# Transformer layer with causal attention and a block-quantised linear layer

A Trainium2 kernel in raw Bass, and a series of changes to it. Each change is traced through the code, then its result is given.

Each engine walks the same list of slots: slot p issues the score matmuls of attention step p, the units that find row maxima for later steps, the value matmuls of earlier steps, and items such as projections and transposes. Scores go to dedicated PSUM banks and are exponentiated by the scalar engine into one of four `probs` buffers. Later keys in diagonal blocks are zeroed on the Pool engine, and the value matmuls accumulate in `acc_bank`. Units and items share a ring of PSUM banks; `USES` records which engine empties each use, and `emptied` makes the tensor engine wait for the use one ring length back. Counting semaphores such as `unit_used`, `scalar_emptied`, `vector_emptied`, `probs_ready` and `values_done` order the engines.

## The inputs

The reference program's inputs, by name, type and shape:

~~~text
L0_attn_x: float32 [4, 2048, 256]
L0_attn_Wq: float32 [256, 256]
L0_attn_Wk: float32 [256, 256]
L0_attn_Wv: float32 [256, 256]
L0_attn_Wo: float32 [256, 256]
L0_attn_bo: float32 [256]
L0_ffn_weight: float32 [256, 256]
L0_ffn_bias: float32 [256]
~~~

## The kernel

This version passes the check below. Parts that the changes do not touch are left out, as marked.

~~~python
import concourse.bass as bass
from concourse import mybir
from contextlib import ExitStack
F32 = mybir.dt.float32
BF16 = mybir.dt.bfloat16
I32 = mybir.dt.int32
ALU = mybir.AluOpType
ACT = mybir.ActivationFunctionType
AX = mybir.AxisListType
P = 128
B, C, E = 4, 2048, 256
H, D = 16, 16
HG = 4
NG = B * H // HG
CHUNK = 512
NCH = B * C // CHUNK
TILES = CHUNK // P
QC = C // CHUNK
KB = C // P
EH = E // P
LEVELS = 3
ROWS = 6 * D
VW = D + 1
SCALE = 1.0 / float(E) ** 0.5
EPS = 1e-5
MASKED = -1e38
BLOCK = 32
FP6_MAX = 7.5
MIN_SCALE = 1e-30
ROUND = 1.5 * 2.0 ** 20
EXPONENT = 0x7F800000
def key_blocks(qc):
    diagonal, full = [TILES * qc + j for j in range(TILES)], list(range(TILES * qc))
    mixed = []
    for kb in diagonal:
        mixed += [kb] + full[:1]
        full = full[1:]
    return mixed + full
NK = NG * QC
QCS = [k % QC for k in range(NK)]
SIZES = [TILES * (qc + 1) for qc in QCS]
FIRSTS = [sum(SIZES[:k]) for k in range(NK)]
STEPS = [(k, kb) for k in range(NK) for kb in key_blocks(QCS[k])]
NS = len(STEPS)
DIAGONAL = [s for s, (k, kb) in enumerate(STEPS) if kb >= TILES * QCS[k]]
DIAGONAL_NO = {s: n for n, s in enumerate(DIAGONAL)}
GROUP_STEPS = NS // NG
NPROBS = 4
UNITS, UNIT_STEPS = [], []
for k in range(NK):
    for t in range(TILES * QCS[k], TILES * (QCS[k] + 1)):
        for c in range(QCS[k] + 1):
            j = t % TILES
# ... lines 54 to 56 left out
UNITS_DONE = [sum(1 for u in UNITS if u[0] <= k) for k in range(NK)]
def unit_width(n):
    k, t, c, first, heads = UNITS[n]
    return CHUNK if c < QCS[k] else (t % TILES + 1) * P
PRO = 19
MAX_LEAD = 21
SLOTS = range(-PRO, NS + 200)
def max_steps_until(p):
    if p < 0:
        return max(0, min(4, 2 * (p + PRO - 10))) + max(0, min(8, 2 * (p + PRO - 13)))
    if p < 7:
        return 12 + (p + 1) * 12 // 7
    if p < 20:
        return 24 + (p - 6) * 17 // 13
    return min(NS, p + MAX_LEAD)
UNITS_AT = {p: [n for m in range(max_steps_until(p - 1) if p > -PRO else 0, max_steps_until(p))
                for n in UNIT_STEPS[m]] for p in SLOTS}
MAX_DONE = [min(p for p in SLOTS if max_steps_until(p) >= FIRSTS[k] + SIZES[k]) for k in range(NK)]
AT, FILLED = {}, {}
def at(kind, p):
    return AT.get((kind, p), [])
def room(engine, p):
    busy = 0 <= p < NS
    if engine == "items":
        return 2.0 if busy else 5.0
    if engine == "vector":
        return (0.9 if UNITS_AT[p] else 2.6) if busy else 6.0
    return (1.6 if p - 1 in DIAGONAL_NO else 2.3) if busy else 6.0
def spend(engine, p, cost):
    FILLED[engine, p] = FILLED.get((engine, p), 0) + cost
def put(engine, p, cost, kind, *which):
    while FILLED.get((engine, p), 0) > 0 and FILLED[engine, p] + cost > room(engine, p):
        p += 1
    spend(engine, p, cost)
    AT.setdefault((kind, p), []).append(which)
    return p
def item(p, cost, *what):
    return put("items", p, cost, *what)
def vector(p, cost, *what):
    return put("vector", p, cost, *what)
def pool(p, cost, *what):
    return put("pool", p, cost, *what)
def sync(p, kind, *which):
    AT.setdefault((kind, p), []).append(which)
def early(n):
    return n < QC
def late(n):
    return n >= NCH - QC
def place_project(n, start):
    quick = early(n)
    gap = 0 if quick else 1
    sync(start, "load_x", n)
    p = vector(start + 1, 0.85, "stats", n, 0)
# ... lines 110 to 195 left out
PROJECTED = {}
for n in range(QC):
    PROJECTED[n] = place_project(n, -PRO + 3 * n)
OUT_AT, DONE_AT = {}, {}
for b in range(B):
# ... lines 201 to 205 left out
    for c in range(QC):
        n = QC * b + c
        k = (QC * (b + 1) - 1) * QC + c
        ready = FIRSTS[k] + SIZES[k] + 6
        free = DONE_AT[n - 1 if n <= NCH - QC else n - 2] + 1 if n else 0
        if late(n) and c == 1:
            free = OUT_AT[n - 1] + 4
        OUT_AT[n] = max(ready, free)
        DONE_AT[n] = place_output(n, OUT_AT[n])
for g in range(NG):
    for c in range(QC):
        p = max(GROUP_STEPS * (g - 1) + 2 + 3 * c, -PRO)
        n = QC * (g // QC) + c
        p = max(p, PROJECTED[n] + 1)
        sync(p, "load_rows", g, c)
        sync(max(p, GROUP_STEPS * (g - 1) + 5 + 3 * c), "load_values", g, c)
vector(-PRO + 4, 3.0, "weights", 0)
vector(-PRO + 6, 3.0, "weights", 1)
item(-PRO + 10, 0.5, "turn_weights")
SLOTS = range(-PRO, max(p for kind, p in AT) + 3)
SCORE_BANKS, ACC_BANK, RING_BANKS = [0, 1, 2], 3, [4, 5, 6, 7]
RING = len(RING_BANKS)
ITEM_KINDS = ("turn_max", "turn_acc", "turn_x", "project", "project_v", "turn_weights", "turn_ctx", "attend", "turn_xd",
              "feed")
BY_SCALAR = ("turn_x", "project", "project_v", "turn_max", "turn_ctx", "turn_xd")
def share(things, slot, slots):
    return things[slot * len(things) // slots:(slot + 1) * len(things) // slots]
USES = []
UNIT_USE, ITEM_USE, ITEM_NO = {}, {}, {}
n_scalar = n_vector = 0
for p in SLOTS:
    for n in UNITS_AT.get(p, []):
        UNIT_USE[n] = len(USES)
        USES.append(("unit", n + 1))
    for kind in ITEM_KINDS:
        for which in at(kind, p):
            what = (kind, *which)
            ITEM_USE[what] = len(USES)
            if kind in BY_SCALAR:
                n_scalar += 1
                ITEM_NO[what] = n_scalar
                USES.append(("scalar", n_scalar))
            else:
                n_vector += 1
                ITEM_NO[what] = n_vector
                USES.append(("vector", n_vector))
def out_set(n):
    return n % 2 if late(n) else 0
def before_in_set(n):
    same = [m for m in range(n) if out_set(m) == out_set(n)]
    return (same[-1] if same else None), len(same)
def layer_kernel(nc, x, wq, wk, wv, wo, bo, wf, bf, out):
    qk_scratch = nc.dram_tensor("qk_scratch", [2, LEVELS, E, B * C], BF16, kind="Internal").ap()
    v_scratch = nc.dram_tensor("v_scratch", [B, QC, H // HG, P, TILES * HG * VW], F32, kind="Internal").ap()
    ctx_scratch = nc.dram_tensor("ctx_scratch", [B, QC, H // HG, P, TILES * HG * D], F32, kind="Internal").ap()
    x_dram = x.rearrange("b (n j p) e -> (b n) p j e", p=P, j=TILES)
    out_dram = out.rearrange("b (n j p) e -> (b n) p j e", p=P, j=TILES)
    with ExitStack() as stack:
        def sbuf(name, shape, dt=F32):
            return stack.enter_context(nc.sbuf_tensor(name, [P] + shape, dt))
        def sem(name):
            return stack.enter_context(nc.semaphore(name))
        ident = sbuf("ident", [P])
        identb = sbuf("identb", [P], BF16)
        maskb = sbuf("maskb", [P], BF16)
        zerob = sbuf("zerob", [CHUNK], BF16)
        onesb = sbuf("onesb", [P], BF16)
        half_power = sbuf("half_power", [TILES])
        w_q = sbuf("w_q", [EH, E])
        w_k = sbuf("w_k", [EH, E])
        w_v = sbuf("w_v", [EH, E])
        w_o = sbuf("w_o", [EH, E])
        w_f = sbuf("w_f", [EH, E])
        w_fT = sbuf("w_fT", [EH, E])
        bias_in = [sbuf(f"bias_in{i}", [E]) for i in range(2)]
        bias_part = sbuf("bias_part", [LEVELS, E], BF16)
        bias_sum = sbuf("bias_sum", [E])
        bias_rows = [sbuf(f"bias_rows{i}", [E], BF16) for i in range(2)]
        k_rows = [sbuf(f"k_rows{u}", [HG, C], BF16) for u in range(2)]
        q_rows = [sbuf(f"q_rows{u}", [QC, HG, CHUNK], BF16) for u in range(2)]
        v_in = [sbuf(f"v_in{u}", [KB, HG * VW]) for u in range(2)]
        probs = [sbuf(f"probs{u}", [HG, CHUNK]) for u in range(NPROBS)]
        acc_sb = sbuf("acc_sb", [CHUNK])
        max_parts = [sbuf(f"max_parts{u}", [HG, TILES, QC]) for u in range(2)]
        neg_rest = [sbuf(f"neg_rest{u}", [HG * TILES]) for u in range(2)]
        neg_max = [sbuf(f"neg_max{u}", [LEVELS, HG * TILES], BF16) for u in range(2)]
# ... lines 292 to 301 left out
        def view(w, n):
            a = taken[0]
            taken[0] += n
            return shop[w][:, a:a + n]
# ... lines 306 to 319 left out
        NB = TILES * E // BLOCK
        HALF = TILES * E // 2
# ... lines 322 to 327 left out
        psum = stack.enter_context(nc.psum_tensor("psum", [P, 8, CHUNK], F32))
        bank = [psum[:, i, :] for i in range(8)]
        acc_bank = bank[ACC_BANK]
        def ring_bank(use):
            return bank[RING_BANKS[use % RING]]
        consts_ready = sem("consts_ready")
# ... lines 334 to 381 left out
        NW = 5
        N_WEIGHTS = NW * 16 + 2 * LEVELS * 16
        def wait(eng, semaphore, value):
            if value > 0:
                eng.wait_ge(semaphore, value)
        def emptied(eng, use):
            if use >= RING:
                by, count = USES[use - RING]
                if by == "unit":
                    eng.wait_ge(unit_used, count)
                elif by == "scalar":
                    eng.wait_ge(scalar_emptied, count)
                else:
                    eng.wait_ge(vector_emptied, count)
        K_STACK = ((0, 3, 0, 1), (3, 2, 0, 1), (5, 1, 0, 1))
        Q_STACK = ((0, 3, 0, 0), (3, 2, 1, 0), (5, 1, 2, 0))
        @block.sync
        def _(sp):
            def load_weights():
                for w_sb, w in ((w_q, wq), (w_k, wk), (w_v, wv), (w_o, wo), (w_f, wf)):
                    sp.dma_start(w_sb[:, :, :], w.rearrange("(e p) n -> p e n", p=P)).then_inc(weights_loaded, 16)
                for b_sb, b in zip(bias_in, (bo, bf)):
                    for l in range(LEVELS):
                        sp.dma_start(b_sb[l:l + 1, :], b.rearrange("(a n) -> a n", a=1)).then_inc(weights_loaded, 16)
            def load_x(n):
                v = n % 2
                if n >= 2:
                    sp.wait_ge(for_scalar, ITEM_NO["turn_x", n - 2, EH - 1])
                sp.dma_start(x_in[v], x_dram[n]).then_inc(x_loaded[v], 16)
            def store_qk(r):
                n, m = divmod(r, 4)
                sp.wait_ge(low_ready, r + 1)
                sp.dma_start(qk_scratch[m // 2, :, (m % 2) * P:(m % 2 + 1) * P, n * CHUNK:(n + 1) * CHUNK]
                             .rearrange("l p n -> p l n"), parts[r % 2]).then_inc(qk_stored[r % 2], 16)
            def store_v(n):
                v = n % 2
                sp.wait_ge(scalar_emptied, ITEM_NO["project_v", n, 1])
                sp.dma_start(v_scratch[n // QC, n % QC].rearrange("g p n -> p g n"),
                             v_out[v].rearrange("p g j h d -> p g (j h d)")).then_inc(v_stored[v], 16)
            def load_rows(g, c):
# ... lines 422 to 427 left out
                for which, rows, stack_ in ((0, q_rows, Q_STACK), (1, k_rows, K_STACK)):
                    for first, count, part, step in stack_:
                        for r in range(count):
                            src = qk_scratch[which, part + step * r, head_row:head_row + HG * D, tokens:tokens + CHUNK]
                            dst = rows[u][(first + r) * D:(first + r + 1) * D]
                            dst = dst[:, :, c * CHUNK:(c + 1) * CHUNK] if which else dst[:, c, :, :]
                            sp.dma_start(dst, src.rearrange("(h r) n -> r h n", h=HG)).then_inc(kq_loaded[u][c], 16)
            def load_values(g, c):
                u, n = g % 2, QC * (g // QC) + c
# ... lines 437 to 449 left out
            def store_ctx(k):
                g, qc = divmod(k, QC)
                sp.wait_ge(vector_emptied, ITEM_NO["turn_acc", k])
                sp.dma_start(ctx_scratch[g // QC, qc, g % QC],
                             ctx_out[k % 2][:, :, :, :].rearrange("p j h d -> p (j h d)")
                             ).then_inc(ctx_stored[k % 2], 16)
            def load_out(n):
# ... lines 457 to 467 left out
                for g in range(H // HG):
                    sp.dma_start(ctx_in[w][:, :, g * HG * D:(g + 1) * HG * D],
                                 ctx_scratch[b, c, g].rearrange("p (j n) -> p j n", j=TILES)
                                 ).then_inc(ctx_loaded[w], 16)
                wait(sp, y_stored[w], 16 * times)
                sp.dma_start(x_mid[w], x_dram[n]).then_inc(x_again[w], 16)
            def store_out(n):
                w = out_set(n)
                sp.wait_ge(vector_emptied, ITEM_NO["feed", n, 1])
                sp.dma_start(out_dram[n], x_mid[w]).then_inc(y_stored[w], 16)
# ... lines 478 to 491 left out
                    load_rows(g, c)
                for g, c in at("load_values", p):
                    load_values(g, c)
                for n, in at("store_out", p):
                    store_out(n)
                for n, in at("load_out", p):
                    load_out(n)
            for w in range(2):
                sp.wait_ge(y_stored[w], 16 * sum(1 for n in range(NCH) if out_set(n) == w))
        @block.gpsimd
        def _(pool):
            nc.gpsimd.memset(ident[:, :], 0.0)
            nc.gpsimd.memset(maskb[:, :], 0.0)
            nc.gpsimd.memset(half_power[:, :], -0.5)
            nc.gpsimd.memset(identb[:, :], 0.0).then_inc(const_step, 1)
            pool.wait_ge(const_step, 1)
            for m in (ident, identb):
                nc.gpsimd.affine_select(out=m[:, :], in_=m[:, :], compare_op=ALU.not_equal, fill=1.0, base=0,
                                        pattern=[[-1, P]], channel_multiplier=1)
            nc.gpsimd.affine_select(out=maskb[:, :], in_=maskb[:, :], compare_op=ALU.is_ge, fill=MASKED, base=0,
                                    pattern=[[-1, P]], channel_multiplier=1).then_inc(consts_ready, 1)
            pool.wait_ge(consts_ready, 1)
            links = [0]
            def link(instruction):
                links[0] += 1
                instruction.then_inc(pool_chain, 1)
                pool.wait_ge(pool_chain, links[0])
            def mask(s):
                k, kb = STEPS[s]
                j = kb - TILES * QCS[k]
                pool.wait_ge(probs_ready, (s + 1) * HG)
                tri = probs[s % NPROBS][:, :, j * P:(j + 1) * P]
                nc.gpsimd.affine_select(out=tri, in_=tri, compare_op=ALU.is_ge, fill=0.0, base=0,
                                        pattern=[[0, HG], [1, P]], channel_multiplier=-1).then_inc(probs_masked, 1)
            def inverse_deviation(inv, mom):
                link(nc.gpsimd.tensor_scalar(inv, mom, EPS, 1.0, ALU.add, ALU.mult))
                return nc.gpsimd.tensor_tensor(out=inv, in0=inv, in1=half_power[:, :], op=ALU.pow)
            def deviation(n):
                pool.wait_ge(moments_ready, n + 1)
                wait(pool, xn_ready, 2 * n)
                inverse_deviation(inv_dev[:, :], moments[:, :, 1]).then_inc(deviation_ready, 1)
            def normal(n, a):
                pool.wait_ge(deviation_ready, n + 1)
                for j in (2 * a, 2 * a + 1):
                    ins = nc.gpsimd.tensor_scalar(x_in[n % 2][:, j, :], x_in[n % 2][:, j, :], moments[:, j, 0:1],
                                                  inv_dev[:, j:j + 1], ALU.subtract, ALU.mult)
                ins.then_inc(xn_ready, 1)
            def split(r):
                v = r % 2
                pool.wait_ge(scalar_emptied, ITEM_NO["project", r // 4, r % 4])
                wait(pool, qk_stored[v], 16 * (r // 2))
                link(nc.gpsimd.tensor_copy(parts[v][:, 0, :], proj[v]))
                nc.gpsimd.tensor_tensor(out=proj[v], in0=proj[v], in1=parts[v][:, 0, :], op=ALU.subtract
                                        ).then_inc(rest_ready, 1)
            def split_low(r):
                v = r % 2
                pool.wait_ge(rest_ready, r + 1)
                link(nc.gpsimd.tensor_copy(parts[v][:, 1, :], proj[v]))
                nc.gpsimd.tensor_tensor(out=parts[v][:, 2, :], in0=proj[v], in1=parts[v][:, 1, :], op=ALU.subtract
                                        ).then_inc(low_ready, 1)
# ... lines 552 to 580 left out
            def blocks(t, a):
                return t[:, a * HALF:(a + 1) * HALF].rearrange("p (a b) -> p a b", b=BLOCK)
            def per_block(s, a):
                return s[:, a * NB // 2:(a + 1) * NB // 2, None].broadcast_to([P, NB // 2, BLOCK])
            def divide(n, a):
                w = out_set(n)
                pool.wait_ge(scale_ready, n + 1)
                nc.gpsimd.tensor_tensor(out=blocks(grid_in[w], a), in0=blocks(grid_in[w], a),
                                        in1=per_block(inv_scale[w], a), op=ALU.mult).then_inc(divided, 1)
            def half(t, a):
                return t[:, a * HALF:(a + 1) * HALF]
# ... lines 592 to 599 left out
            def odd_back(n, a):
                w = out_set(n)
                nc.gpsimd.tensor_tensor(out=half(odd_sum[w], a), in0=half(odd_sum[w], a), in1=half(shift_hi[w], a),
                                        op=ALU.subtract).then_inc(odd_ready, 1)
# ... lines 604 to 611 left out
            def even_back(n, a):
                w = out_set(n)
                nc.gpsimd.tensor_tensor(out=half(grid[w], a), in0=half(grid[w], a), in1=half(shift_lo[w], a),
                                        op=ALU.subtract).then_inc(even_ready, 1)
            def dequantise(n, a):
                w = out_set(n)
                pool.wait_ge(grid_ready, 2 * n + a + 1)
                nc.gpsimd.tensor_tensor(out=blocks(grid[w], a), in0=blocks(grid[w], a),
                                        in1=per_block(block_scale[w], a), op=ALU.mult).then_inc(xd_ready, 1)
            for u in range(2):
                nc.gpsimd.memset(k_rows[u][ROWS:ROWS + LEVELS, :, :], 1.0).then_inc(rows_of_ones, 1)
                pool.wait_ge(rows_of_ones, u + 1)
            for p in SLOTS:
# ... lines 625 to 650 left out
                for n, a in at("dequantise", p):
                    dequantise(n, a)
        @block.scalar
        def _(act):
            act.wait_ge(zeros_ready, 1)
            def probabilities(s, h):
                k, kb = STEPS[s]
                a = max(kb - TILES * QCS[k], 0) * P
                n = s * HG + h
                if h == 0:
                    wait(act, values_done, s - NPROBS + 1)
                act.wait_ge(scores_ready, n + 1)
                nc.scalar.activation(probs[s % NPROBS][:, h, a:CHUNK], bank[SCORE_BANKS[n % 3]][:, a:CHUNK], ACT.Exp,
                                     scale=SCALE).then_inc(probs_ready, 1)
            def copy_acc(k):
                act.wait_ge(values_done, FIRSTS[k] + SIZES[k])
                if k:
                    act.wait_ge(for_vector, ITEM_NO["turn_acc", k - 1])
                nc.scalar.copy(acc_sb[:, :], acc_bank).then_inc(acc_copied, 1)
            def take_turned_max(k):
                act.wait_ge(for_scalar, ITEM_NO["turn_max", k])
                wait(act, row_loaded[k % 2], 48 * (k // 2))
                nc.scalar.copy(max_rows[k % 2][0:LEVELS * HG * TILES, :],
                               ring_bank(ITEM_USE["turn_max", k])[0:LEVELS * HG * TILES, :].bitcast(BF16)[:, 0:P]
                               ).then_inc(scalar_emptied, 1)
            def take_turned_x(n, e):
                act.wait_ge(for_scalar, ITEM_NO["turn_x", n, e])
                nc.scalar.copy(xnT[n % 2][:, e, :], ring_bank(ITEM_USE["turn_x", n, e])).then_inc(scalar_emptied, 1)
            def take_projected(n, m):
                r = 4 * n + m
                act.wait_ge(for_scalar, ITEM_NO["project", n, m])
                wait(act, low_ready, r - 1)
                nc.scalar.copy(proj[r % 2], ring_bank(ITEM_USE["project", n, m])).then_inc(scalar_emptied, 1)
            def take_projected_v(n, j):
                act.wait_ge(for_scalar, ITEM_NO["project_v", n, j])
                wait(act, v_stored[n % 2], 16 * (n // 2))
                nc.scalar.copy(v_out[n % 2][:, :, 2 * j:2 * j + 2, :, 0:D],
                               ring_bank(ITEM_USE["project_v", n, j])
                               .rearrange("p (j g h d) -> p g j h d", j=2, g=H // HG, h=HG)
                               ).then_inc(scalar_emptied, 1)
            def take_turned_ctx(n, e):
# ... lines 692 to 694 left out
                if before is not None:
                    act.wait_ge(for_vector, ITEM_NO["feed", before, 1])
                nc.scalar.copy(outT[w][:, e, :], ring_bank(ITEM_USE["turn_ctx", n, e])).then_inc(scalar_emptied, 1)
            def take_turned_xd(n, e):
                act.wait_ge(for_scalar, ITEM_NO["turn_xd", n, e])
                act.wait_ge(for_vector, ITEM_NO["attend", n, 1])
                nc.scalar.copy(outT[out_set(n)][:, e, :], ring_bank(ITEM_USE["turn_xd", n, e])
                               ).then_inc(scalar_emptied, 1)
            def take_items(p):
                for k, in at("turn_max", p):
                    take_turned_max(k)
                for n, e in at("turn_x", p):
                    take_turned_x(n, e)
                for n, m in at("project", p):
                    take_projected(n, m)
                for n, j in at("project_v", p):
                    take_projected_v(n, j)
                for n, e in at("turn_ctx", p):
                    take_turned_ctx(n, e)
                for n, e in at("turn_xd", p):
                    take_turned_xd(n, e)
            for p in SLOTS:
                if p == 0:
                    act.wait_ge(wf_ready, 1)
                for h in range(HG):
                    if 0 <= p < NS:
                        probabilities(p, h)
                    if h == 0:
                        take_items(p - 1)
                for k in range(NK):
                    if p == FIRSTS[k] + SIZES[k] + 1:
                        copy_acc(k)
        @block.vector
        def _(dve):
            for u in range(2):
                nc.vector.memset(v_out[u][:, :, :, :, D:VW], 1.0)
            for u in range(2):
                nc.vector.memset(bias_rows[u][:, :], 0.0)
            nc.vector.memset(onesb[:, :], 1.0)
            nc.vector.memset(zerob[:, :], 0.0).then_inc(zeros_ready, 1)
            links = [0]
            def link(instruction):
                links[0] += 1
                instruction.then_inc(vector_chain, 1)
                dve.wait_ge(vector_chain, links[0])
            WB = EH * E // BLOCK
            wf_flat = w_f[:, :, :].rearrange("p e n -> p (e n)")
            w_lo, w_hi, w_even, w_odd = (probs[0][:, h, :] for h in range(HG))
            def split_bias():
                dve.wait_ge(weights_loaded, N_WEIGHTS)
                dve.wait_ge(consts_ready, 1)
                dve.wait_ge(zeros_ready, 1)
                L = slice(0, LEVELS)
# ... lines 748 to 759 left out
            def scale_weights():
                t3 = wf_flat.rearrange("p (a b) -> p a b", b=BLOCK)
                amax, scale, inv = block_max[0][:, 0:WB], block_scale[0][:, 0:WB], inv_scale[0][:, 0:WB]
                link(nc.vector.tensor_reduce(amax, t3, AX.X, ALU.max, apply_absolute_value=True))
                link(nc.vector.tensor_scalar(scale, amax, 1.0 / FP6_MAX, MIN_SCALE, ALU.mult, ALU.max))
                link(nc.vector.reciprocal(inv, scale))
                link(nc.vector.tensor_tensor(out=t3, in0=t3, in1=inv[:, :, None].broadcast_to([P, WB, BLOCK]),
                                             op=ALU.mult))
                link(nc.vector.tensor_scalar(w_lo.bitcast(I32), wf_flat.bitcast(I32), EXPONENT, None,
                                             ALU.bitwise_and))
                link(nc.vector.tensor_scalar(w_hi, w_lo, 1.0, ROUND + 0.125, ALU.max, ALU.mult))
                link(nc.vector.tensor_scalar(w_lo, w_lo, 1.0, ROUND, ALU.max, ALU.mult))
            def round_weights():
                for total, shift in ((w_even, w_lo), (w_odd, w_hi)):
                    link(nc.vector.tensor_tensor(out=total, in0=wf_flat, in1=shift, op=ALU.add))
                    link(nc.vector.tensor_tensor(out=total, in0=total, in1=shift, op=ALU.subtract))
                link(nc.vector.tensor_tensor(out=w_even, in0=w_even, in1=w_odd, op=ALU.min))
                nc.vector.tensor_tensor(out=wf_flat.rearrange("p (a b) -> p a b", b=BLOCK),
                                        in0=w_even.rearrange("p (a b) -> p a b", b=BLOCK),
                                        in1=block_scale[0][:, 0:WB][:, :, None].broadcast_to([P, WB, BLOCK]),
                                        op=ALU.mult).then_inc(wf_ready, 1)
            def take_unit(n):
                k, t, c, first, heads = UNITS[n]
                width = unit_width(n)
                dve.wait_ge(unit_ready, n + 1)
                nc.vector.tensor_reduce(max_parts[k % 2][:, first:first + heads, t % TILES, c],
                                        ring_bank(UNIT_USE[n])[:, 0:heads * width]
                                        .rearrange("p (h n) -> p h n", h=heads), AX.X, ALU.max).then_inc(unit_used, 1)
            def maximum(k):
                dve.wait_ge(unit_used, UNITS_DONE[k])
                wait(dve, neg_ready, k - 1)
                nc.vector.tensor_reduce(neg_rest[k % 2][:, :].rearrange("p (h t) -> p h t", h=HG),
                                        max_parts[k % 2][:, :, :, 0:QCS[k] + 1], AX.X, ALU.max, negate=True
                                        ).then_inc(max_ready, 1)
            def normalise(k):
                turned = ring_bank(ITEM_USE["turn_acc", k]).rearrange("p (j h d) -> p j h d", j=TILES, h=HG)
                dve.wait_ge(for_vector, ITEM_NO["turn_acc", k])
                nc.vector.reciprocal(inv_den[:, :, :], turned[:, :, :, D]).then_inc(den_inverted, 1)
                dve.wait_ge(den_inverted, k + 1)
                wait(dve, ctx_stored[k % 2], 16 * (k // 2))
                nc.vector.tensor_tensor(out=ctx_out[k % 2][:, :, :, :], in0=turned[:, :, :, 0:D],
                                        in1=inv_den[:, :, :, None].broadcast_to([P, TILES, HG, D]),
                                        op=ALU.mult).then_inc(vector_emptied, 1)
            def take_turned_weights():
                dve.wait_ge(for_vector, ITEM_NO["turn_weights",])
                nc.vector.tensor_copy(w_fT[:, :, :], ring_bank(ITEM_USE["turn_weights",])
                                      .rearrange("p (e n) -> p e n", e=EH)).then_inc(vector_emptied, 1)
            def add_to_x(n, a, what):
                w = out_set(n)
                mine = x_mid[w][:, 2 * a:2 * a + 2, :]
                dve.wait_ge(for_vector, ITEM_NO[what, n, a])
                nc.vector.tensor_tensor(out=mine, in0=ring_bank(ITEM_USE[what, n, a])
                                        .rearrange("p (j e) -> p j e", e=E), in1=mine, op=ALU.add
                                        ).then_inc(vector_emptied, 1)
            def take_items(p):
                for k, in at("turn_acc", p):
                    normalise(k)
                for nothing in at("turn_weights", p):
                    take_turned_weights()
                for n, a in at("attend", p):
                    dve.wait_ge(x_again[out_set(n)], 16 * (before_in_set(n)[1] + 1))
                    add_to_x(n, a, "attend")
                for n, a in at("feed", p):
                    add_to_x(n, a, "feed")
            def statistics(n, a):
                dve.wait_ge(x_loaded[n % 2], 16 * (n // 2 + 1))
                for j in (2 * a, 2 * a + 1):
                    ins = nc.vector.bn_stats(stats[:, j, :], x_in[n % 2][:, j, :])
                link(ins)
            def moments_of(n):
                wait(dve, xn_ready, 2 * n)
                for j in range(TILES):
                    ins = nc.vector.bn_aggr(moments[:, j, :], stats[:, j, :])
                ins.then_inc(moments_ready, 1)
# ... lines 834 to 839 left out
            def quick_split(r):
                v = r % 2
                dve.wait_ge(scalar_emptied, ITEM_NO["project", r // 4, r % 4])
                wait(dve, qk_stored[v], 16 * (r // 2))
                link(nc.vector.tensor_copy(parts[v][:, 0, :], proj[v]))
                nc.vector.tensor_tensor(out=proj[v], in0=proj[v], in1=parts[v][:, 0, :], op=ALU.subtract
# ... lines 846 to 871 left out
            def half(t, a):
                return t[:, a * HALF:(a + 1) * HALF]
            def blocks(t, a):
                return half(t, a).rearrange("p (a b) -> p a b", b=BLOCK)
            def largest_of_blocks(n, a):
                w = out_set(n)
                dve.wait_ge(xn2_ready, 2 * n + a + 1)
                link(nc.vector.tensor_reduce(block_max[w][:, a * NB // 2:(a + 1) * NB // 2], blocks(grid_in[w], a),
                                             AX.X, ALU.max, apply_absolute_value=True))
# ... lines 881 to 908 left out
            def shift_low(n):
                w = out_set(n)
                nc.vector.tensor_scalar(shift_lo[w], shift_lo[w], 1.0, ROUND, ALU.max, ALU.mult
                                        ).then_inc(shifts_ready, 1)
# ... lines 913 to 920 left out
            def quick_even_back(n, a):
                w = out_set(n)
                nc.vector.tensor_tensor(out=half(grid[w], a), in0=half(grid[w], a), in1=half(shift_lo[w], a),
                                        op=ALU.subtract).then_inc(even_ready, 1)
            def lower(n, a):
                w = out_set(n)
                dve.wait_ge(even_ready, 2 * n + a + 1)
                dve.wait_ge(odd_ready, 2 * n + a + 1)
                nc.vector.tensor_tensor(out=half(grid[w], a), in0=half(grid[w], a), in1=half(odd_sum[w], a),
                                        op=ALU.min).then_inc(grid_ready, 1)
            def projection_work(p):
                for n, a in at("stats", p):
                    statistics(n, a)
                for n, in at("moments", p):
                    moments_of(n)
                for n, a in at("quick_normal", p):
                    quick_normal(n, a)
                for r, in at("quick_split", p):
                    quick_split(r)
            def output_work(p):
                for n, a in at("stats2", p):
                    statistics2(n, a)
                for n, in at("moments2", p):
                    moments_of2(n)
                for n, a in at("quick_normal2", p):
                    quick_normal2(n, a)
                for n, a in at("block_max", p):
                    largest_of_blocks(n, a)
                for n, in at("scale", p):
                    scales(n)
                for n, a in at("quick_divide", p):
                    quick_divide(n, a)
                for n, in at("exponent", p):
                    exponent(n)
                for n, in at("shift_high", p):
                    shift_high(n)
                for n, in at("shift_low", p):
                    shift_low(n)
                for n, a in at("quick_even", p):
                    quick_even(n, a)
                for n, a in at("quick_even_back", p):
                    quick_even_back(n, a)
                for n, a in at("grid", p):
                    lower(n, a)
            for p in SLOTS:
                units = UNITS_AT.get(p, [])
                for i in range(4):
                    for n in share(units, i, 4):
                        take_unit(n)
                    if i == 0:
                        take_items(p - 1)
                    if i == (1 if p >= 0 else 3):
                        projection_work(p)
                    if i == 2:
                        output_work(p)
                for k, in at("maximum", p):
                    maximum(k)
                for step, in at("weights", p):
                    if step == 0:
                        split_bias()
                        scale_weights()
                    else:
                        round_weights()
        @block.tensor
        def _(pe):
            pe.wait_ge(consts_ready, 1)
            pe.wait_ge(weights_loaded, N_WEIGHTS)
            pe.wait_ge(zeros_ready, 1)
            nc.tensor.matmul(acc_bank, zerob[:, 0:P], zerob[:, :], start=True, stop=True)
            def unit(n):
                k, t, c, first, heads = UNITS[n]
                g, qc = divmod(k, QC)
                u, width = g % 2, unit_width(n)
                if n == UNITS_DONE[k - 1] * (k > 0):
                    pe.wait_ge(kq_loaded[u][qc], 192 * (g // 2 + 1))
                emptied(pe, UNIT_USE[n])
                dst = ring_bank(UNIT_USE[n])
                for i in range(heads):
                    ins = nc.tensor.matmul(dst[:, i * width:(i + 1) * width],
                                           q_rows[u][0:ROWS, qc, first + i, t % TILES * P:(t % TILES + 1) * P],
                                           k_rows[u][0:ROWS, first + i, c * CHUNK:c * CHUNK + width],
                                           start=True, stop=c < qc)
                    if c == qc:
                        ins = nc.tensor.matmul(dst[:, (i + 1) * width - P:(i + 1) * width], identb[:, :], maskb[:, :],
                                               start=False, stop=True)
                ins.then_inc(unit_ready, 1)
            def scores(s, h):
                k, kb = STEPS[s]
                g, qc = divmod(k, QC)
                u, a, n = g % 2, max(kb - TILES * qc, 0) * P, s * HG + h
                if s == FIRSTS[k] and h == 0:
                    pe.wait_ge(row_loaded[k % 2], 48 * (k // 2 + 1))
                    if k == 0:
                        pe.wait_ge(rows_of_ones, 2)
                wait(pe, probs_ready, n - 2)
                nc.tensor.matmul(bank[SCORE_BANKS[n % 3]][:, a:CHUNK],
                                 k_rows[u][0:ROWS + LEVELS, h, kb * P:(kb + 1) * P],
                                 q_rows[u][0:ROWS + LEVELS, qc, h, a:CHUNK],
                                 start=True, stop=True).then_inc(scores_ready, 1)
            def values(s):
                k, kb = STEPS[s]
                g, qc = divmod(k, QC)
                u, a = g % 2, max(kb - TILES * qc, 0) * P
                if s in DIAGONAL_NO:
                    pe.wait_ge(probs_masked, DIAGONAL_NO[s] + 1)
                else:
                    pe.wait_ge(probs_ready, (s + 1) * HG)
                if s == FIRSTS[k]:
                    pe.wait_ge(v_loaded[u][qc], 16 * (g // 2 + 1))
                    wait(pe, acc_copied, k)
                for h in range(HG):
                    ins = nc.tensor.matmul(psum[32 * h:32 * h + VW, ACC_BANK, a:CHUNK],
                                           v_in[u][:, kb, h * VW:(h + 1) * VW], probs[s % NPROBS][:, h, a:CHUNK],
                                           start=s == FIRSTS[k], stop=s == FIRSTS[k] + SIZES[k] - 1)
                ins.then_inc(values_done, 1)
# ... lines 1036 to 1072 left out
            def project_v(n, j):
                pe.wait_ge(scalar_emptied, ITEM_NO["turn_x", n, EH - 1])
                use = ITEM_USE["project_v", n, j]
                emptied(pe, use)
                linear(use, (2 * j, 2 * j + 1), xnT[n % 2], w_v, True).then_inc(for_scalar, 1)
            def turn_weights():
                pe.wait_ge(wf_ready, 1)
# ... lines 1080 to 1086 left out
            def bias(use, i):
                nc.tensor.matmul(ring_bank(use), onesb[:, :], bias_rows[i][:, None, :].broadcast_to([P, 2, E]),
                                 start=True, stop=False)
            def attend(n, a):
# ... lines 1091 to 1094 left out
                bias(use, 0)
                linear(use, (2 * a, 2 * a + 1), outT[out_set(n)], w_o, False).then_inc(for_vector, 1)
            def feed(n, a):
                pe.wait_ge(scalar_emptied, ITEM_NO["turn_xd", n, EH - 1])
# ... lines 1099 to 1101 left out
                bias(use, 1)
                linear(use, (2 * a, 2 * a + 1), outT[out_set(n)], w_fT, False).then_inc(for_vector, 1)
            def items(p):
                for k, in at("turn_max", p):
                    turn_max(k)
                for k, in at("turn_acc", p):
                    turn_acc(k)
                for n, e in at("turn_x", p):
                    pe.wait_ge(xn_ready, 2 * n + 2)
                    turn_tiles(ITEM_USE["turn_x", n, e], x_in[n % 2], e)
                for n, m in at("project", p):
                    project(n, m)
                for n, j in at("project_v", p):
                    project_v(n, j)
                for nothing in at("turn_weights", p):
                    turn_weights()
                for n, e in at("turn_ctx", p):
                    pe.wait_ge(ctx_loaded[out_set(n)], 16 * H // HG * (before_in_set(n)[1] + 1))
                    turn_tiles(ITEM_USE["turn_ctx", n, e], ctx_in[out_set(n)], e)
                for n, a in at("attend", p):
                    attend(n, a)
                for n, e in at("turn_xd", p):
                    pe.wait_ge(xd_ready, 2 * n + 2)
                    turn_tiles(ITEM_USE["turn_xd", n, e],
                               grid[out_set(n)].rearrange("p (j e) -> p j e", j=TILES), e)
                for n, a in at("feed", p):
                    feed(n, a)
            for p in SLOTS:
                units = UNITS_AT.get(p, [])
                for h in range(HG):
                    if 0 <= p < NS:
                        scores(p, h)
                    for n in share(units, h, HG):
                        unit(n)
                    if h == 1 and p % 2 and 0 <= p - 3 < NS:
                        values(p - 3)
                        values(p - 2)
                items(p)
_INS = ["L0_attn_x", "L0_attn_Wq", "L0_attn_Wk", "L0_attn_Wv", "L0_attn_Wo", "L0_attn_bo", "L0_ffn_weight",
        "L0_ffn_bias"]
def kernel(**inputs):
    import numpy as np
    import concourse.bacc as bacc
    from concourse import mybir as mb
    from concourse.bass_utils import run_bass_kernel_spmd
    nc = bacc.Bacc("TRN2", target_bir_lowering=False, num_devices=1)
    arrays, args = {}, []
    for name in _INS:
        a = np.ascontiguousarray(inputs[name])
        arrays[f"in_{name}"] = a
        args.append(nc.dram_tensor(f"in_{name}", a.shape, mb.dt.from_np(a.dtype), kind="ExternalInput").ap())
    out = nc.dram_tensor("out", (B, C, E), F32, kind="ExternalOutput").ap()
# ... lines 1154 to 1157 left out
~~~

## The check

Each version is built for the chip and then run in the instruction-level simulator with its race detector on. The run must end, and the outputs must be finite and agree with the reference within bounds. A version can fail by a data race (a PSUM bank conflict among them), a semaphore race, a deadlock, NaN or inf, wrong values, a read of memory that it has not written, or a refusal by the build. The simulator fills memory that was never written with NaN and refuses most reads of bytes that still belong to an earlier tile.

## Change 1, to the kernel above

~~~diff
--- before.py
+++ after.py
@@ -223,8 +223,8 @@
 vector(-PRO + 6, 3.0, "weights", 1)
 item(-PRO + 10, 0.5, "turn_weights")
 SLOTS = range(-PRO, max(p for kind, p in AT) + 3)
-SCORE_BANKS, ACC_BANK, RING_BANKS = [0, 1, 2], 3, [4, 5, 6, 7]
-RING = len(RING_BANKS)
+SCORE_BANKS, ACC_BANK, RING_BANKS = [0, 1, 2, 3], 4, [5, 6, 7]
+NSCORE, RING = len(SCORE_BANKS), len(RING_BANKS)
 ITEM_KINDS = ("turn_max", "turn_acc", "turn_x", "project", "project_v", "turn_weights", "turn_ctx", "attend", "turn_xd",
               "feed")
 BY_SCALAR = ("turn_x", "project", "project_v", "turn_max", "turn_ctx", "turn_xd")
@@ -660,7 +660,7 @@
                 if h == 0:
                     wait(act, values_done, s - NPROBS + 1)
                 act.wait_ge(scores_ready, n + 1)
-                nc.scalar.activation(probs[s % NPROBS][:, h, a:CHUNK], bank[SCORE_BANKS[n % 3]][:, a:CHUNK], ACT.Exp,
+                nc.scalar.activation(probs[s % NPROBS][:, h, a:CHUNK], bank[SCORE_BANKS[n % NSCORE]][:, a:CHUNK], ACT.Exp,
                                      scale=SCALE).then_inc(probs_ready, 1)
             def copy_acc(k):
                 act.wait_ge(values_done, FIRSTS[k] + SIZES[k])
@@ -717,10 +717,10 @@
                 if p == 0:
                     act.wait_ge(wf_ready, 1)
                 for h in range(HG):
+                    if h == 0:
+                        take_items(p - 1)
                     if 0 <= p < NS:
                         probabilities(p, h)
-                    if h == 0:
-                        take_items(p - 1)
                 for k in range(NK):
                     if p == FIRSTS[k] + SIZES[k] + 1:
                         copy_acc(k)
@@ -964,11 +964,10 @@
                     lower(n, a)
             for p in SLOTS:
                 units = UNITS_AT.get(p, [])
+                take_items(p - 1)
                 for i in range(4):
                     for n in share(units, i, 4):
                         take_unit(n)
-                    if i == 0:
-                        take_items(p - 1)
                     if i == (1 if p >= 0 else 3):
                         projection_work(p)
                     if i == 2:
@@ -1012,8 +1011,8 @@
                     pe.wait_ge(row_loaded[k % 2], 48 * (k // 2 + 1))
                     if k == 0:
                         pe.wait_ge(rows_of_ones, 2)
-                wait(pe, probs_ready, n - 2)
-                nc.tensor.matmul(bank[SCORE_BANKS[n % 3]][:, a:CHUNK],
+                wait(pe, probs_ready, n - NSCORE + 1)
+                nc.tensor.matmul(bank[SCORE_BANKS[n % NSCORE]][:, a:CHUNK],
                                  k_rows[u][0:ROWS + LEVELS, h, kb * P:(kb + 1) * P],
                                  q_rows[u][0:ROWS + LEVELS, qc, h, a:CHUNK],
                                  start=True, stop=True).then_inc(scores_ready, 1)
~~~

The change gives the scores a fourth PSUM bank, leaves three banks in the ring, and moves each `take_items(p - 1)` ahead of its slot's other work on the scalar and vector engines. Two things are to be checked: whether every three-bank `emptied` wait is met by work its engine reaches without waiting on a later tensor instruction, and whether `probs_ready` at `n - NSCORE + 1` covers the last read of the score bank being overwritten.

`USES` lists a slot's units and then its items, the order in which the tensor engine issues them, and `emptied` makes use i wait for use i - 3, which was issued before it. If that is a unit, `take_unit` reads it in its own slot, in the order of issue. If that is an item of slot p, its reader takes it first thing in slot p + 1. On the scalar engine only slot p stands ahead, and its `probabilities(p, h)` need scores issued before `items(p)`. On the vector engine the units of slot p were also issued before `items(p)`, and in the prologue `quick_split` stands behind all of them. Neither `probabilities(p + 1, 0)` nor a unit of slot p + 1 has to come first, so these waits are met.

Scores now use banks 0 to 3, the accumulator bank 4, the ring 5 to 7. Score n overwrites the bank of score n - 4. The activation that read it is the (n - 3)th to raise `probs_ready`, and `n - NSCORE + 1` is n - 3. The scalar queue is strict FIFO, so the count covers that read.

Verdict: it passes the check.

Result: the version passed the check.

## Change 2, to the kernel above

~~~diff
--- before.py
+++ after.py
@@ -999,10 +999,7 @@
                     ins = nc.tensor.matmul(dst[:, i * width:(i + 1) * width],
                                            q_rows[u][0:ROWS, qc, first + i, t % TILES * P:(t % TILES + 1) * P],
                                            k_rows[u][0:ROWS, first + i, c * CHUNK:c * CHUNK + width],
-                                           start=True, stop=c < qc)
-                    if c == qc:
-                        ins = nc.tensor.matmul(dst[:, (i + 1) * width - P:(i + 1) * width], identb[:, :], maskb[:, :],
-                                               start=False, stop=True)
+                                           start=True, stop=True)
                 ins.then_inc(unit_ready, 1)
             def scores(s, h):
                 k, kb = STEPS[s]
~~~

The change drops the matmul that added `maskb` to the diagonal block in `unit`, so every unit holds plain products and each matmul carries `stop=True`. Two things are to be checked: whether a row shift taken over keys past the diagonal leaves exponentials and row sums that normalise to the reference, and whether `unit_ready` still rises once per unit, on the last matmul into its ring bank.

A diagonal unit ends at column `(t % TILES + 1) * P`, so a row's maximum now also takes in up to 127 later keys of its own block. `maximum` negates it, and the scores matmul adds it through the rows of 1.0 in `k_rows`, moving every key of a row by one amount. Causality rests elsewhere: `mask` writes 0.0 over later keys in the diagonal blocks of `probs`, and `values` waits for `probs_masked`. `normalise` divides by column `D`, summed from the same probabilities, so the common factor cancels. With `SCALE` 1/16, only a surplus near 1,400 in a 16-term product would drive a row's exponentials out of fp32.

Each head's matmul writes its own `width` columns of the ring bank. `start=True` clears written-bits, not data, and no later matmul accumulates there. After the loop `ins` is the last head's matmul, and `ins.then_inc(unit_ready, 1)` stands outside the loop, once per unit. Matmuls complete in program order, as the Trainium skill's TensorE page states, so `unit_ready >= n + 1` covers every head.

Verdict: it passes the check.

Result: the version passed the check.

## Change 3, on top of change 2

~~~diff
--- before.py
+++ after.py
@@ -24,6 +24,7 @@
 SCALE = 1.0 / float(E) ** 0.5
 EPS = 1e-5
 MASKED = -1e38
+LOWEST = -3e38
 BLOCK = 32
 FP6_MAX = 7.5
 MIN_SCALE = 1e-30
@@ -267,7 +268,7 @@
             return stack.enter_context(nc.semaphore(name))
         ident = sbuf("ident", [P])
         identb = sbuf("identb", [P], BF16)
-        maskb = sbuf("maskb", [P], BF16)
+        causal = sbuf("causal", [CHUNK])
         zerob = sbuf("zerob", [CHUNK], BF16)
         onesb = sbuf("onesb", [P], BF16)
         half_power = sbuf("half_power", [TILES])
@@ -501,14 +502,15 @@
         @block.gpsimd
         def _(pool):
             nc.gpsimd.memset(ident[:, :], 0.0)
-            nc.gpsimd.memset(maskb[:, :], 0.0)
+            nc.gpsimd.memset(causal[:, :], 0.0)
             nc.gpsimd.memset(half_power[:, :], -0.5)
             nc.gpsimd.memset(identb[:, :], 0.0).then_inc(const_step, 1)
             pool.wait_ge(const_step, 1)
             for m in (ident, identb):
                 nc.gpsimd.affine_select(out=m[:, :], in_=m[:, :], compare_op=ALU.not_equal, fill=1.0, base=0,
                                         pattern=[[-1, P]], channel_multiplier=1)
-            nc.gpsimd.affine_select(out=maskb[:, :], in_=maskb[:, :], compare_op=ALU.is_ge, fill=MASKED, base=0,
+            triangle = causal[:, CHUNK - P:CHUNK]
+            nc.gpsimd.affine_select(out=triangle, in_=triangle, compare_op=ALU.is_ge, fill=MASKED, base=0,
                                     pattern=[[-1, P]], channel_multiplier=1).then_inc(consts_ready, 1)
             pool.wait_ge(consts_ready, 1)
             links = [0]
@@ -782,6 +784,16 @@
                 k, t, c, first, heads = UNITS[n]
                 width = unit_width(n)
                 dve.wait_ge(unit_ready, n + 1)
+                if c == QCS[k]:
+                    if n == 0:
+                        dve.wait_ge(consts_ready, 1)
+                    for i in range(heads):
+                        mine = ring_bank(UNIT_USE[n])[:, i * width:(i + 1) * width]
+                        ins = nc.vector.tensor_tensor_reduce(
+                            out=mine, in0=mine, in1=causal[:, CHUNK - width:CHUNK], scale=1.0, scalar=LOWEST, op0=ALU.add, op1=ALU.max,
+                            accum_out=max_parts[k % 2][:, first + i, t % TILES, c:c + 1])
+                    ins.then_inc(unit_used, 1)
+                    return
                 nc.vector.tensor_reduce(max_parts[k % 2][:, first:first + heads, t % TILES, c],
                                         ring_bank(UNIT_USE[n])[:, 0:heads * width]
                                         .rearrange("p (h n) -> p h n", h=heads), AX.X, ALU.max).then_inc(unit_used, 1)
@@ -1130,8 +1142,7 @@
                         scores(p, h)
                     for n in share(units, h, HG):
                         unit(n)
-                    if h == 1 and p % 2 and 0 <= p - 3 < NS:
-                        values(p - 3)
+                    if h == 1 and 0 <= p - 2 < NS:
                         values(p - 2)
                 items(p)
 _INS = ["L0_attn_x", "L0_attn_Wq", "L0_attn_Wk", "L0_attn_Wv", "L0_attn_Wo", "L0_attn_bo", "L0_ffn_weight",
~~~

The change masks diagonal units on the vector engine, adding `causal` in place in the ring bank with a fused maximum, and issues `values` once per slot instead of in pairs. Two things are to be checked: whether `unit_used` rises only after every head's write to the ring bank and `max_parts` is covered, and whether each `values(p - 2)` can have its `probs_masked`, `probs_ready` and `acc_copied` waits met at its new place.

In a diagonal unit head i reads and writes columns `i * width:(i + 1) * width` of the ring bank and one `max_parts` element at `first + i`, so no head touches a byte that another writes. `ins` leaves the loop as the last head's instruction and carries the unit's only `unit_used` increment. The vector queue is strict FIFO, and `moments_of` in the passing kernel already lets the last of several vector instructions raise the count for all of them, so the count stands for all heads. `emptied` waits for it before the bank is refilled, and `maximum` waits for `UNITS_DONE[k]`. Unit 0 is diagonal, so its `consts_ready` wait precedes every read of `causal`.

`values(p - 2)` needs probabilities whose scores were issued two slots earlier; odd slots of the version it starts from already issue it at that distance. Step `FIRSTS[k]` now falls in slot `FIRSTS[k] + 2` and needs `acc_copied` at k. `copy_acc(k - 1)` ends scalar slot `FIRSTS[k] + 1`, and the last step it awaits, `FIRSTS[k] - 1`, is issued in tensor slot `FIRSTS[k] + 1`. All three waits look back to work already issued.

Verdict: it passes the check.

Result: the version passed the check.

## Change 4, on top of change 3

~~~diff
--- before.py
+++ after.py
@@ -269,6 +269,7 @@
         ident = sbuf("ident", [P])
         identb = sbuf("identb", [P], BF16)
         causal = sbuf("causal", [CHUNK])
+        masked = sbuf("masked", [CHUNK])
         zerob = sbuf("zerob", [CHUNK], BF16)
         onesb = sbuf("onesb", [P], BF16)
         half_power = sbuf("half_power", [TILES])
@@ -788,9 +789,9 @@
                     if n == 0:
                         dve.wait_ge(consts_ready, 1)
                     for i in range(heads):
-                        mine = ring_bank(UNIT_USE[n])[:, i * width:(i + 1) * width]
                         ins = nc.vector.tensor_tensor_reduce(
-                            out=mine, in0=mine, in1=causal[:, CHUNK - width:CHUNK], scale=1.0, scalar=LOWEST, op0=ALU.add, op1=ALU.max,
+                            out=masked[:, 0:width], in0=ring_bank(UNIT_USE[n])[:, i * width:(i + 1) * width],
+                            in1=causal[:, CHUNK - width:CHUNK], scale=1.0, scalar=LOWEST, op0=ALU.add, op1=ALU.max,
                             accum_out=max_parts[k % 2][:, first + i, t % TILES, c:c + 1])
                     ins.then_inc(unit_used, 1)
                     return
~~~

The change sends the full-width output of the diagonal `tensor_tensor_reduce` to a new SBUF buffer, `masked`, instead of writing it back into the ring bank. Two things are to be checked: whether successive writes to the one `masked` buffer, across heads and units, are ordered as the race detector requires, and whether the `masked` allocation fits beside the other SBUF buffers.

Every pass of the loop over `heads` writes `masked[:, 0:width]`, always from column 0, and there is one `masked` buffer. In unit 0, which is diagonal and 128 columns wide, head 0 writes columns 0 to 127 and head 1 writes the same bytes next. The waits on `unit_ready` and `consts_ready` stand ahead of the loop. Nothing inside it is wrapped in `link`, and only the last head's instruction raises `unit_used`, which `take_unit` does not wait for. In the version it starts from, each head wrote its own columns of the ring bank. Here two vector instructions write one range with no semaphore between them, and program order on the engine does not count as one for the detector. The first diagonal unit is a data race on `masked`.

The allocation is 512 fp32 elements, 2,048 bytes of the roughly 208 KiB usable per partition, and does not decide the outcome. No line reads `masked`; only `accum_out` is used, so a chip would not be harmed and it is the simulator's rule that is broken.

Verdict: it fails with a data race.

Result: the version failed with a data race.

~~~text
RaceCondition: Single-core race (core 0)
WRITE(masked) without proper synchronization with prior op WRITE(masked) which is DVE instruction #107, but this WRITE is only synchronized with DVE instructions through #104.
Prior Instruction I-11119 : DVE TENSOR_TENSOR_REDUCE_ADD_MAX wait:S[consts_ready]>=1 out=[dt.float32@masked_set:[[512, 128], [1, 128]], dt.float32@max_parts0_set:[[64, 128], [1, 1]]] in=[dt.float32@psum_set+3584:[[4096, 128], [1, 128]], dt.float32@causal_set+384:[[512, 128], [1, 128]], -300000000000000000000000000000000000000, 1] isa_opcode=174 verify=True op_name=TENSOR_TENSOR_REDUCE_ADD_MAX rd1_en=True subdim=0 shape=CustomDveShape.TTSS imm2=0.0 row=1 perf_max=0 stateful=False 
[cut]
~~~

## Change 5, on top of change 1

~~~diff
--- before.py
+++ after.py
@@ -717,10 +717,10 @@
                 if p == 0:
                     act.wait_ge(wf_ready, 1)
                 for h in range(HG):
+                    if 0 <= p < NS:
+                        probabilities(p, h)
                     if h == 0:
                         take_items(p - 1)
-                    if 0 <= p < NS:
-                        probabilities(p, h)
                 for k in range(NK):
                     if p == FIRSTS[k] + SIZES[k] + 1:
                         copy_acc(k)
@@ -964,7 +964,6 @@
                     lower(n, a)
             for p in SLOTS:
                 units = UNITS_AT.get(p, [])
-                take_items(p - 1)
                 for i in range(4):
                     for n in share(units, i, 4):
                         take_unit(n)
~~~

The change removes the vector loop's `take_items(p - 1)` call and moves the scalar engine's call back behind `probabilities(p, 0)`, with three ring banks kept. Two things are to be checked: whether every item counted for the vector engine in `USES` is still read and raises `vector_emptied`, and whether the previous slot's items can all be issued before the scalar engine passes `probabilities(p, 0)`.

`USES` still lists `turn_acc`, `turn_weights`, `attend` and `feed` as emptied by the vector engine. The printed increments of `vector_emptied` stand in `normalise`, `take_turned_weights` and `add_to_x`, which are called from the vector engine's `take_items`. The removed line was that function's only call, so `vector_emptied` stays at 0.

`turn_weights`, requested at slot -9, is vector item 1. With `RING` = 3, the third use behind it finds `("vector", 1)` in `USES[use - RING]` and executes `wait_ge(vector_emptied, 1)`. The tensor engine issues in order and stops there. The vector engine goes on into `take_unit` and waits for a `unit_ready` count that only a unit behind the stop could raise. The scalar, Pool and sync engines depend on those two for their inputs and come to wait as well. The circle is closed.

The scalar engine's order is no part of it: below slot 0 `if 0 <= p < NS` skips `probabilities`, so there its items are still taken first in the slot. The deadlock falls in the prologue.

Verdict: it deadlocks.

Result: the version deadlocked.

~~~text
DeadlockException: Deadlock detected!
simulate(): machine quiescent with 28 timeline(s) still parked — deadlock:
  core 0 I-106: parked on SemWait { wait: SyncWait { sync_type: semaphore, id: 119, ant_name: Some("low_ready"), wait_mode: sem_ge_imm, wait_value: Some(9), wait_reg: None }, receive_overhead_ns: 0 }
  core 0 I-11120: parked on SemWait { wait: SyncWait { sync_type: semaphore, id: 142, ant_name: Some("unit_ready"), wait_mode: sem_ge_imm, wait_value: Some(3), wait_reg: None }, receive_overhead_ns: 7 }
  core 0 I-11122: parked on DeviceAcquire { device: Engine { engine: DVE, component: WAIT_STAGE }, role: OTHER, parts: DeviceParts { mask: 65535, mode: 0 } }
  core 0 I-16766: parked on DeviceAcquire { device: Engine { engine: PE, component: WAIT_STAGE }, role: OTHER, parts: DeviceParts { mask: 65535, mode: 0 } }
[cut]
~~~

## Change 6, on top of change 1

~~~diff
--- before.py
+++ after.py
@@ -717,10 +717,10 @@
                 if p == 0:
                     act.wait_ge(wf_ready, 1)
                 for h in range(HG):
+                    if 0 <= p < NS:
+                        probabilities(p, h)
                     if h == 0:
                         take_items(p - 1)
-                    if 0 <= p < NS:
-                        probabilities(p, h)
                 for k in range(NK):
                     if p == FIRSTS[k] + SIZES[k] + 1:
                         copy_acc(k)
@@ -968,6 +968,8 @@
                 for i in range(4):
                     for n in share(units, i, 4):
                         take_unit(n)
+                    if i == 0:
+                        take_items(p - 1)
                     if i == (1 if p >= 0 else 3):
                         projection_work(p)
                     if i == 2:
~~~

The change moves the scalar engine's `take_items(p - 1)` back behind `probabilities(p, 0)` and adds a vector call after the first share of units, keeping the one at the slot's head. Two things are to be checked: whether the previous slot's items fit three ring banks until the scalar engine passes `probabilities(p, 0)`, and whether each vector item is taken exactly once, so that `vector_emptied` matches `ITEM_NO`.

Below slot 0 the test `0 <= p < NS` skips `probabilities(p, h)`, so the scalar engine's `take_items(p - 1)` is still the first work of every prologue slot. Whether a slot's items fit three banks behind `probabilities(p, 0)` is a question for slot 0 onwards, and the break comes before that.

The vector loop now calls `take_items(p - 1)` at the head of the slot and again after the first share of units, and each call walks the same `at(kind, p)` lists. The first vector item is `turn_weights`, requested at slot -9. In the slot after it, `take_turned_weights` copies the ring bank into `w_fT` twice. Both copies wait on `for_vector` at the same number, which the first has already found reached, and no wait stands on the first copy's `vector_emptied` increment. Two unordered writes of `w_fT` are a data race. `vector_emptied` also reaches 2 while `ITEM_NO` is 1, and `add_to_x` would later add `attend` and `feed` twice, but `turn_weights` is met first.

Verdict: it fails with a data race.

Result: the version failed with a data race.

~~~text
RaceCondition: Single-core race (core 0)
WRITE(w_fT) without proper synchronization with prior op WRITE(w_fT) which is DVE instruction #106, but this WRITE is only synchronized with DVE instructions through #104.
Prior Instruction I-11116 : DVE TensorCopy wait:S[for_vector]>=1 out=[dt.float32@w_fT_set:[[512, 128], [1, 512]]] in=[dt.float32@psum_set+2560:[[4096, 128], [1, 512]]]  update:S[vector_emptied]++1
Current Instruction I-11118 : DVE TensorCopy wait:S[for_vector]>=1 out=[dt.float32@w_fT_set:[[512, 128], [1, 512]]] in=[dt.float32@psum_set+2560:[[4096, 128], [1, 512]]]  update:S[vector_emptied]++1
  Fi
~~~

## Change 7, on top of change 1

~~~diff
--- before.py
+++ after.py
@@ -660,7 +660,7 @@
                 if h == 0:
                     wait(act, values_done, s - NPROBS + 1)
                 act.wait_ge(scores_ready, n + 1)
-                nc.scalar.activation(probs[s % NPROBS][:, h, a:CHUNK], bank[SCORE_BANKS[n % NSCORE]][:, a:CHUNK], ACT.Exp,
+                nc.scalar.activation(probs[s % NPROBS][:, h, a:CHUNK], bank[SCORE_BANKS[n % 3]][:, a:CHUNK], ACT.Exp,
                                      scale=SCALE).then_inc(probs_ready, 1)
             def copy_acc(k):
                 act.wait_ge(values_done, FIRSTS[k] + SIZES[k])
~~~

The change makes the activation in `probabilities` choose its score bank by `n % 3`, while `scores` goes on choosing by `n % NSCORE` among four banks. Two things are to be checked: whether `probabilities(s, h)` reads the bank that `scores(s, h)` wrote, and whether the `probs_ready` and `scores_ready` waits keep each activation's read apart from every tensor write to the same bank.

`scores(0, 3)` has n = 3 and writes `bank[SCORE_BANKS[3 % NSCORE]]`, bank 3. The activation for n = 3 now reads `SCORE_BANKS[3 % 3]`, bank 0, which holds the scores of head 0. At n = 3 the two indices part for the first time, so probabilities are wrong; that would show when the outputs are compared.

The next score, n = 4, is `scores(1, 0)` and writes columns 128 to 511 of bank 0. Its wait is `probs_ready` at `n - NSCORE + 1` = 1, which covers activation 0 only. Activation 3 waits for `scores_ready` at 4, reads bank 0, and is the one that raises `probs_ready` to 4. So score 4 may start once activation 0 is done, while activation 3 is still reading bank 0 on the same partitions. Nothing orders the two. The Trainium skill's PSUM page says that two engines on one bank and quadrant at once collide in hardware without arbitration. The conflict arises at step 1, long before any output is compared.

Verdict: it fails with a data race.

Result: the version failed with a data race.

~~~text
PsumBankConflict: PSUM bank conflict (core 0): PE WRITE(psum) and the earlier Activation READ(psum) both use PSUM bank 0, partitions 0-31, and nothing orders them: the earlier instruction is Activation instruction #37 and engine PE is only synchronized with Activation instructions through #34. Two engines may not access one 2048-byte PSUM bank within the same 32-partition quadrant at the same time, reads included and whether or not their bytes overlap (here partitions 0-127 on Activation and 0-127 on PE): the bank is one single-ported RAM per partition and the hardware does not arbitrate. On trn2 the NEFF runs to completion and NRT reports TRAINIUM_NC_ERROR_TYPE_PSUM_COLLISION (NRT_EXEC_COMPLETED_WITH_ERR, code 1004), a colliding read can return corrupted data and a colliding Activation or DVE write is mostly dropped; measured for every pairing of a PE write, an Activation read or write and a DVE read or write in one block, clean across quadrants and across banks. Order the two with a semaphore wait, or put them on different banks. (neuron-cc's scheduler fences such pairs, in a pass concourse does not run; Tile serializes the accesses to each PSUM bank.)
[cut]
~~~

## Change 8, to the kernel above

~~~diff
--- before.py
+++ after.py
@@ -1133,8 +1133,7 @@
                         scores(p, h)
                     for n in share(units, h, HG):
                         unit(n)
-                    if h == 1 and p % 2 and 0 <= p - 3 < NS:
-                        values(p - 3)
+                    if h == 1 and 0 <= p - 2 < NS:
                         values(p - 2)
                 items(p)
 _INS = ["L0_attn_x", "L0_attn_Wq", "L0_attn_Wk", "L0_attn_Wv", "L0_attn_Wo", "L0_attn_bo", "L0_ffn_weight",
~~~

The change issues `values(p - 2)` in every slot instead of issuing two steps together in each odd slot. Two things are to be checked: whether every step from 0 to `NS - 1` is still issued once and in order, so that `values_done` matches its waiters, and whether the waits on `probs_masked`, `probs_ready` and `acc_copied` can be met from the new positions in the tensor stream.

The slots are consecutive, and `0 <= p - 2 < NS` holds for p = 2 to 641, so steps 0 to 639 are each issued once and in order. `SLOTS` runs that far, since the last output chunk is placed from `FIRSTS[63] + SIZES[63] + 6` = 646. Each call raises `values_done` once. `probabilities(s, 0)` needs the count s - 3, that is `values(s - 4)`, issued in slot s - 2; `copy_acc(k)` needs `FIRSTS[k] + SIZES[k]`, issued by slot `FIRSTS[k] + SIZES[k] + 1`, the slot in which it runs. The counts agree.

`values(p - 2)` needs `probs_ready` at `(p - 1) * HG`, whose scores stand in slot p - 2, or `probs_masked`, whose `mask` waits for the same count. Odd slots already issue it at this distance. For step `FIRSTS[k]`, in slot `FIRSTS[k] + 2`, `acc_copied` must be k. `copy_acc(k - 1)` closes scalar slot `FIRSTS[k] + 1`, after `values(FIRSTS[k] - 1)` from tensor slot `FIRSTS[k] + 1`. Every wait looks back to issued work.

Verdict: it passes the check.

Result: the version passed the check.

## Change 9, on top of change 3

~~~diff
--- before.py
+++ after.py
@@ -1142,7 +1142,8 @@
                         scores(p, h)
                     for n in share(units, h, HG):
                         unit(n)
-                    if h == 1 and 0 <= p - 2 < NS:
+                    if h == 1 and p % 2 and 0 <= p - 3 < NS:
+                        values(p - 3)
                         values(p - 2)
                 items(p)
 _INS = ["L0_attn_x", "L0_attn_Wq", "L0_attn_Wk", "L0_attn_Wv", "L0_attn_Wo", "L0_attn_bo", "L0_ffn_weight",
~~~

The change restores the paired issue of `values(p - 3)` and `values(p - 2)` in odd slots, keeping the vector engine's masking of diagonal units. Two things are to be checked: whether the scalar engine's `values_done` wait for a free `probs` buffer can be met before the tensor engine needs its next probabilities, and whether the pairs cover every step once, with `acc_copied` read before the next accumulation starts.

With four `probs` buffers, `probabilities(s, 0)` waits for `values_done` at s - 3, which means that `values(s - 4)` is complete. For even s, slot s - 1 is odd and issues steps s - 4 and s - 3. For odd s, slot s - 2 issues steps s - 5 and s - 4. Either way the awaited step stands in the tensor stream before slot s, ahead of `scores(s, 0)`. The vector engine's masking touches ring banks and `max_parts`, not `probs`, so the scalar engine's wait is met.

Odd p from 3 to 641 gives the pairs (0, 1) up to (638, 639), each of the 640 steps once and in order. `FIRSTS[k]` is a multiple of 4, so step `FIRSTS[k]` is the first of a pair, issued in slot `FIRSTS[k] + 3`, and waits for `acc_copied` at k before its `start=True` matmuls. `copy_acc(k - 1)` runs at the end of scalar slot `FIRSTS[k] + 1` and needs `values(FIRSTS[k] - 1)`, the second of the pair in tensor slot `FIRSTS[k] + 1`. The copy therefore precedes the overwrite, and nothing waits on later tensor work.

Verdict: it passes the check.

Result: the version passed the check.
